# A change to a kernel

A Trainium2 kernel in raw Bass. Each change is traced through the code before it is run; then its result is given, and at the end why.

## The reference

~~~python
import numpy as np
import jax
import jax.numpy as jnp
def _softmax(x, axis=-1):
    return jax.nn.softmax(x, axis=axis)
def _gelu(x):
    return jax.nn.gelu(x, approximate=True)
def _silu(x):
    return jax.nn.silu(x)
def _sigmoid(x):
    return jax.nn.sigmoid(x)
def _layernorm(x, axis=-1, eps=1e-5):
    m = jnp.mean(x, axis=axis, keepdims=True)
    v = jnp.var(x, axis=axis, keepdims=True)
    return (x - m) / jnp.sqrt(v + eps)
def _scatter_add(tgt, idx, src, axis=0):
    return tgt.at[idx].add(src)
def _segment_sum(src, seg, n):
    return jax.ops.segment_sum(src, seg, n)
kernel_name = 'mk_adj_resnorm_d1_adj_64_16c427'
def setup_inputs(seed: int = 0):
    np.random.seed(seed)
    _w = jnp.asarray
    def _rec_inputs():
        import jax
        import jax.numpy as jnp
        _gk = jax.random.key(seed)
        x = -9.806e-05 + 1 * jax.random.normal(jax.random.fold_in(_gk, 1), (8192, 64), jnp.float32)
        _a = jax.random.bernoulli(jax.random.fold_in(_gk, 2), 0.00195312, (8192, 8192))
        _a = jnp.logical_or(_a, jnp.swapaxes(_a, -1, -2))
        _a = jnp.logical_or(_a, jnp.eye(8192, dtype=bool))
        _af = _a.astype(jnp.float32)
        adj = _af
        return x, adj
    x, adj = _rec_inputs()
    def _L0_gnn_setup():
        import jax, jax.numpy as jnp
        import numpy as np
        N, D_IN, D_OUT = (8192, 64, 64)
        MAX_NEIGH = 100
        DECAY = 0.5
        key = jax.random.key(seed)
        k1, k2, k3, k4 = jax.random.split(key, 4)
        stdv = 1.0 / np.sqrt(D_OUT)
        inputs = {'input': jax.random.normal(k1, (N, D_IN), dtype=jnp.float32), 'adj': jax.random.randint(k2, (N, N), 0, 2).astype(jnp.float32), 'weight': jax.random.uniform(k3, (D_IN, D_OUT), minval=-stdv, maxval=stdv, dtype=jnp.float32), 'bias': jax.random.uniform(k4, (D_OUT,), minval=-stdv, maxval=stdv, dtype=jnp.float32)}
        return inputs
    _L0_gnn_all = _L0_gnn_setup()
    _L0_gnn_in = {k: v for k, v in _L0_gnn_all.items() if k in ('weight', 'bias', )}
    del _L0_gnn_all
    return {
        "x": x,
        "adj": adj,
        "L0_gnn_weight": _L0_gnn_in["weight"],
        "L0_gnn_bias": _L0_gnn_in["bias"],
    }
def reference(x, adj, L0_gnn_weight, L0_gnn_bias):
    import jax
    import jax.numpy as jnp
    def _L0_gnn_ref(input, adj, weight, bias):
        import jax, jax.numpy as jnp
        import numpy as np
        N, D_IN, D_OUT = (8192, 64, 64)
        MAX_NEIGH = 100
        DECAY = 0.5
        support = input @ weight
        mask = (adj != 0).astype(support.dtype)
        rank = jnp.cumsum(mask, axis=1)
        deg = rank[:, -1:]
        k = jnp.minimum(deg, float(MAX_NEIGH))
        pos = rank - (deg - k)
        w = mask * jnp.where(pos > 0, DECAY ** (k - pos), 0.0)
        out = w @ support + bias
        return out
    x = _layernorm(x + _L0_gnn_ref(x, adj, L0_gnn_weight, L0_gnn_bias), axis=-1)
    return x
_drawn_inputs = setup_inputs
def setup_inputs(seed=0):
    import zlib
    import numpy as np
    out = dict(_drawn_inputs(seed))
    spreads = {}
    factors = {}
    for name, (base, spread) in spreads.items():
        noise = np.random.default_rng([zlib.crc32(name.encode()), seed]).standard_normal(out[name].shape)
        drawn = base * np.exp(spread * noise) if base else spread * noise
        out[name] = jnp.asarray(drawn.astype(out[name].dtype))
    for name, factor in factors.items():
        out[name] = (out[name] * factor).astype(out[name].dtype)
    return out
~~~

## The kernel

This version passes the check below.

~~~python
def bass_decayed_graph_layernorm(nc, x_columns, adj_blocks, weight, bias, out):
    from contextlib import ExitStack
    from concourse import mybir
    fp32, bf16, fp16 = mybir.dt.float32, mybir.dt.bfloat16, mybir.dt.float16
    u16, i32 = mybir.dt.uint16, mybir.dt.int32
    ALU = mybir.AluOpType
    ACT = mybir.ActivationFunctionType
    AX = mybir.AxisListType
    P = 128
    D, N = x_columns.shape
    GROUPS, BLOCKS, ROWS = adj_blocks.shape[1], adj_blocks.shape[3], adj_blocks.shape[4]
    CHAINS = 2
    CS = range(CHAINS)
    SLABS = N // (ROWS * CHAINS)
    PAIRS = N // P // 2
    STEPS = SLABS * PAIRS
    BANK = 512
    HALVES = ROWS // BANK
    TILES = ROWS // P
    HI, LO, OVER = 0, 1, 2
    UNITS = 4
    MASKS = 7
    X_BUFFERS = 2
    AHEAD = [6, 4, 2, 1]
    TWO = 2
    WINDOW = slice(96, 128)
    X_LOAD, X_MASK = 6, 12
    WTS = 4
    ADD_X, TURN = 2, (3, 4)
    NORM_FIRST, NORM_LAST = (6, 8), (8, 10)
    PARTS = 2
    assert PARTS * D == P
    MAX_NEIGH = 100
    OWN = 128
    START = 255
    SPENT = START - MAX_NEIGH
    ABSENT = OWN + SPENT
    ONE = (134 << 7) - 128
    SMALL = 127 - MAX_NEIGH
    TOP = 14
    BIAS, MANTISSA = 127, 23
    EPS = 1e-5
    HALF = N // 2
    PREP = BANK // D
    PREPS = N // P // PREP
    LEFT = 2 * PAIRS
    ADDED, TURNED, STATS, MOMENTS, VAR, CENTRED, SCALED = range(1, 8)
    NORM = SCALED
    CONSTS = 12
    LAST_ROW = 64 + P - 1 - 96
    with ExitStack() as ctx:
        def sb(name, shape, dt):
            return ctx.enter_context(nc.sbuf_tensor(name, shape, dt))
        def pb(name, shape, dt):
            return ctx.enter_context(nc.psum_tensor(name, shape, dt))
        def sem(name):
            return ctx.enter_context(nc.semaphore(name))
        adj_ring = [sb(f"adj_ring{r}", [P, BLOCKS, ROWS], fp32) for r in range(UNITS)]
        mask = [sb(f"mask{i}", [P, 2, CHAINS, ROWS], bf16) for i in range(MASKS)]
        left_adj = sb("left_adj", [P, ROWS], fp32)
        left = [sb(f"left{i}", [P, ROWS], bf16) for i in range(X_BUFFERS)]
        rows = [sb(f"rows{i}", [P, CHAINS, ROWS], bf16) for i in range(X_BUFFERS)]
        wts = [[sb(f"wts{c}_{i}", [P, ROWS], bf16) for i in range(WTS)] for c in CS]
        x_cols = sb("x_cols", [P, HALF], fp32)
        x_left = sb("x_left", [P, LEFT], fp32)
        w_sb = sb("w_sb", [P, D], fp32)
        largest = sb("largest", [P, PREPS + 1], fp32)
        largest_row = sb("largest_row", [P, 1], fp32)
        exponent = sb("exponent", [1, 4], fp32)
        scales = sb("scales", [P, 3], fp32)
        ident = sb("ident", [P, P], fp32)
        ones_f = sb("ones_f", [1, P], fp32)
        but_last = sb("but_last", [1, P], fp32)
        shift = sb("shift", [P, 1], fp32)
        first = sb("first", [P, ROWS], bf16)
        support = sb("support", [P, PAIRS, 2, PARTS, D], fp16)
        sup_left = sb("sup_left", [P, PARTS, D], fp16)
        count_hi = sb("count_hi", [P, P], bf16)
        count_lo = sb("count_lo", [P, P], bf16)
        count_all = sb("count_all", [P, P], bf16)
        count_left = [sb(f"count_left{c}", [P, P], bf16) for c in CS]
        count_rows = sb("count_rows", [P, P], bf16)
        bias_sb = sb("bias_sb", [P, 1], fp32)
        sums = [sb(f"sums{c}", [P, ROWS], fp32) for c in CS]
        sup_first = sums[CHAINS - 1][:, 0:PREP * D]
        y = [sb(f"y{c}", [P, TILES, D], fp32) for c in CS]
        halves = [sb(f"halves{c}", [P, TILES, 6], fp32) for c in CS]
        moments = [sb(f"moments{c}", [P, TILES, 2], fp32) for c in CS]
        var = [sb(f"var{c}", [P, TILES], fp32) for c in CS]
        inv = [sb(f"inv{c}", [P, TILES], fp32) for c in CS]
        minus_half = sb("minus_half", [P, TILES], fp32)
        result = [sb(f"result{c}", [P, TILES, D], fp32) for c in CS]
        count = [pb(f"count{c}", [P, ROWS], fp32) for c in CS]
        acc = [pb(f"acc{c}", [P, ROWS], fp32) for c in CS]
        prep_bank = [t[:, h * BANK:(h + 1) * BANK] for t in count + acc for h in range(HALVES)]
        turned, spread_scales = count[0][0:1, 0:P], count[0][:, P:P + 3]
        left_bank = count[0][0:LEFT, 2 * P:2 * P + D]
        prep_steps = [(quarter, b) for first in (0, 1) for b in (LO, HI) for quarter in (first, first + 2)]
        def of_step(s, part):
            quarter, b = prep_steps[s]
            return support[:, quarter * PREP:(quarter + 1) * PREP, b, part, :]
        def unscaled(s):
            return (prep_bank[s] if s else sup_first).rearrange("p (t d) -> p t d", d=D)
        def up_scale(s):
            return scales[:, 2:3]
        const_steps = sem("const_steps")
        consts_made = sem("consts_made")
        w_loaded = sem("w_loaded")
        cols_loaded = [sem(f"cols_loaded{h}") for h in range(2)]
        bias_loaded = sem("bias_loaded")
        x_left_made = sem("x_left_made")
        sup_summed = sem("sup_summed")
        left_summed = sem("left_summed")
        first_copied = sem("first_copied")
        scale_steps = sem("scale_steps")
        largest_found = sem("largest_found")
        turned_made = sem("turned_made")
        scales_spread = sem("scales_spread")
        scales_made = sem("scales_made")
        sup_upper = sem("sup_upper")
        sup_lower = sem("sup_lower")
        adj_loaded = [sem(f"adj_loaded{r}") for r in range(UNITS)]
        left_loaded = sem("left_loaded")
        mask_ready = [sem(f"mask_ready{c}") for c in CS]
        left_ready = sem("left_ready")
        carried = [sem(f"carried{c}") for c in CS]
        row_saved = [sem(f"row_saved{i}") for i in range(MASKS)]
        counted = [sem(f"counted{c}") for c in CS]
        wts_ready = [sem(f"wts_ready{c}") for c in CS]
        summed = [sem(f"summed{c}") for c in CS]
        sums_copied = [sem(f"sums_copied{c}") for c in CS]
        freed = [sem(f"freed{c}") for c in CS]
        turns_made = [sem(f"turns_made{c}") for c in CS]
        norm_steps = [sem(f"norm_steps{c}") for c in CS]
        inverted = [sem(f"inverted{c}") for c in CS]
        stored = [sem(f"stored{c}") for c in CS]
        stored_last = [sem(f"stored_last{c}") for c in CS]
        evictions = []
        for i in range(STEPS):
            evictions += [(LO, i), (HI, i)]
            if i > 0 and i % PAIRS == 0:
                evictions.append((OVER, i // PAIRS - 1))
        evictions.append((OVER, SLABS - 1))
        number = {what: e for e, what in enumerate(evictions)}
        def turning(e):
            b, i = evictions[e]
            return i % PAIRS if b == LO and i >= PAIRS and i % PAIRS in TURN else None
        def chains_of(e):
            return [c for c in CS if TURN[c] != turning(e)] + [c for c in CS if TURN[c] == turning(e)]
        carries = []
        for i in range(STEPS):
            carries.append(i)
            if i > 0 and i % PAIRS == 0:
                carries.append((OVER, i // PAIRS - 1))
        carries.append((OVER, SLABS - 1))
        carry_number = {what: k for k, what in enumerate(carries)}
        units = [(c, i, TWO) for i in range(0, STEPS - TWO, TWO) for c in CS]
        units += [(c, i, 1) for i in range(STEPS - TWO, STEPS) for c in CS]
        unit_of = {(c, i + k): (u, k) for u, (c, i, pairs) in enumerate(units) for k in range(pairs)}
        def compared_by(i):
            return min(STEPS, i + AHEAD[min(i // PAIRS, SLABS - 1)])
        def x_of(slab, c):
            part, first = divmod((c * SLABS + slab) * ROWS, HALF)
            return slice(part * D, (part + 1) * D), slice(first, first + ROWS)
        of_groups = adj_blocks.rearrange("s g p b r -> (s g) p b r")
        block = ctx.enter_context(nc.Block())
        @block.sync
        def _(sp):
            def load(u):
                c, i, pairs = units[u]
                if u >= UNITS:
                    c_before, i_before, pairs_before = units[u - UNITS]
                    sp.wait_ge(mask_ready[c_before], i_before + pairs_before)
                g, k = divmod(i, TWO)
                sp.dma_start(adj_ring[u % UNITS][:, 0:2 * pairs, :],
                             of_groups[c * SLABS * GROUPS + g, :, 2 * k:2 * (k + pairs), :])\
                  .then_inc(adj_loaded[u % UNITS], 16)
            def load_left(slab):
                if slab > 0:
                    sp.wait_ge(left_ready, slab)
                for c in CS:
                    for k in range(2):
                        for b, p in ((HI, P - 1), (LO, 0)):
                            sp.dma_start(left_adj[4 * c + 2 * k + b::8, :],
                                         adj_blocks[c * SLABS + slab, :, p, 2 * k + b, :])\
                              .then_inc(left_loaded, 16)
            for h in range(2):
                sp.dma_start(w_sb[h * D:(h + 1) * D, :], weight).then_inc(w_loaded, 16)
            sp.dma_start(x_cols[0:D, :], x_columns[:, 0:HALF]).then_inc(cols_loaded[0], 16)
            for u in range(UNITS):
                load(u)
            sp.dma_start(bias_sb[D:P, :], bias.rearrange("(d a) -> d a", a=1))\
              .then_inc(bias_loaded, 16)
            for u in range(UNITS, len(units)):
                load(u)
                if u % PAIRS == X_LOAD:
                    load_left(u // PAIRS)
            for c in CS:
                sp.wait_ge(norm_steps[c], SLABS * NORM)
                sp.dma_start(out[c * SLABS + SLABS - 1, :, :, :], result[c][:, :, :])\
                  .then_inc(stored_last[c], 16)
            for c in CS:
                sp.wait_ge(stored[c], (SLABS - 1) * 16)
                sp.wait_ge(stored_last[c], 16)
        @block.gpsimd
        def _(pool):
            def step(made):
                made.then_inc(const_steps, 1)
            for t in [count_hi, count_lo] + count_left:
                step(pool.memset(t[:, :], 0.0))
            step(pool.memset(count_all[:, :], -1.0))
            step(pool.memset(ident[:, :], 0.0))
            step(pool.memset(x_left[:, :], 0.0))
            step(pool.memset(but_last[:, :], 1.0))
            step(pool.memset(shift[:, :], -float(OWN * ABSENT)))
            step(pool.memset(first[:, :], 0.0))
            pool.wait_ge(const_steps, 10)
            for t, later in ((count_hi, 0), (count_lo, 1)):
                step(pool.affine_select(out=t[:, :], in_=t[:, :], compare_op=ALU.is_ge, fill=-1.0,
                                        base=later, pattern=[[1, P]], channel_multiplier=-1))
            pool.wait_ge(const_steps, 12)
            for t, later in ((count_hi, 0), (count_lo, 1)):
                step(pool.affine_select(out=t[:, :], in_=t[:, :], compare_op=ALU.not_equal,
                                        fill=float(OWN), base=-later, pattern=[[-1, P]],
                                        channel_multiplier=1))
            pool.wait_ge(const_steps, 14)
            pool.memset(count_hi[:, P - 1:P], 0.0).then_inc(consts_made, 1)
            pool.memset(count_lo[:, P - 1:P], -1.0 / OWN).then_inc(consts_made, 1)
            pool.memset(count_all[:, P - 1:P], -1.0 / OWN).then_inc(consts_made, 1)
            pool.memset(but_last[0:1, P - 1:P], 0.0).then_inc(consts_made, 1)
            pool.affine_select(out=ident[:, :], in_=ident[:, :], compare_op=ALU.not_equal, fill=1.0,
                               base=0, pattern=[[-1, P]], channel_multiplier=1).then_inc(consts_made, 1)
            pool.memset(ones_f[:, :], 1.0).then_inc(consts_made, 1)
            pool.memset(minus_half[:, :], -0.5).then_inc(consts_made, 1)
            pool.memset(bias_sb[0:D, :], 0.0).then_inc(consts_made, 1)
            pool.memset(sup_left[:, :, :], 0.0).then_inc(consts_made, 1)
            pool.memset(largest[:, PREPS:PREPS + 1], 0.0).then_inc(consts_made, 1)
            pool.affine_select(out=shift[:, :], in_=shift[:, :], compare_op=ALU.not_equal, fill=float(ONE),
                               base=1 - P, pattern=[[0, 1]], channel_multiplier=1).then_inc(consts_made, 1)
            pool.affine_select(out=first[:, :], in_=first[:, :], compare_op=ALU.not_equal, fill=float(START),
                               base=1 - P, pattern=[[0, ROWS]], channel_multiplier=1).then_inc(consts_made, 1)
            pool.wait_ge(consts_made, CONSTS)
            for h in range(2):
                pool.wait_ge(cols_loaded[h], 16)
                if h > 0:
                    pool.wait_ge(x_left_made, h)
                pool.tensor_copy(x_left[h * D:(h + 1) * D, h * PAIRS:(h + 1) * PAIRS]
                                 .rearrange("d (k a) -> d k a", a=2),
                                 x_cols[h * D:(h + 1) * D, :]
                                 .rearrange("d (k a) -> d k a", a=2 * P)[:, :, ::2 * P - 1])\
                    .then_inc(x_left_made, 1)
            pool.wait_ge(x_left_made, 2)
            step(pool.memset(count_rows[:, :], 0.0))
            steps = 15
            pool.wait_ge(const_steps, steps)
            def fill(at, value, base, pattern):
                step(pool.affine_select(out=at, in_=at, compare_op=ALU.not_equal, fill=value,
                                        base=base, pattern=pattern, channel_multiplier=1))
            def by_block(t, a):
                return t[:, 0:LEFT].rearrange("p (k a) -> p k a", a=a)
            for c in CS:
                own = by_block(count_left[c], 4)
                fill(own, OWN + 1.0, 5 - P - 4 * c, [[8, GROUPS], [1, 4]])
                steps += 1
                pool.wait_ge(const_steps, steps)
                fill(own[:, 1:GROUPS, 0], 1.0, 8 - P - 4 * c, [[8, GROUPS - 1]])
                steps += 1
                pool.wait_ge(const_steps, steps)
                fill(own[:, :, 2], 1.0, 6 - P - 4 * c, [[8, GROUPS]])
                steps += 1
                pool.wait_ge(const_steps, steps)
            by_pair = by_block(count_rows, 2)
            for at, value, base, pattern in ((by_pair[:, :, 1], -1.0, 1 - PAIRS, [[1, PAIRS]]),
                                             (by_pair[:, 1:PAIRS, 0], -1.0, 1 - PAIRS, [[1, PAIRS - 1]]),
                                             (by_pair[:, 0:1, 0], 1.0, -LAST_ROW, [[0, 1]])):
                fill(at, value, base, pattern)
                steps += 1
                pool.wait_ge(const_steps, steps)
            for t in rows:
                pool.memset(t[:, :, :], 0.0).then_inc(consts_made, 1)
            pool.wait_ge(consts_made, CONSTS + X_BUFFERS)
            def invert(slab, c):
                pool.wait_ge(norm_steps[c], slab * NORM + VAR)
                pool.tensor_tensor(inv[c][:, :], var[c][:, :], minus_half[:, :], ALU.pow)\
                    .then_inc(inverted[c], 1)
            def store(slab, c):
                pool.wait_ge(norm_steps[c], slab * NORM + SCALED)
                pool.dma_start(out[c * SLABS + slab, :, :, :], result[c][:, :, :])\
                    .then_inc(stored[c], 16)
            def save_row(i):
                slab, n = divmod(i, PAIRS)
                if n == 0 and slab >= X_BUFFERS:
                    for c in CS:
                        pool.wait_ge(counted[c], number[OVER, slab - X_BUFFERS] + 1)
                for c in CS:
                    pool.wait_ge(carried[c], carry_number[i] + 1)
                pool.dma_start(rows[slab % X_BUFFERS][n:n + 1, :, :],
                               mask[i % MASKS][P - 1:P, HI, :, :]).then_inc(row_saved[i % MASKS], 16)
            for i in range(STEPS):
                slab, n = divmod(i, PAIRS)
                save_row(i)
                for c in CS:
                    if slab > 0 and n == NORM_FIRST[c]:
                        invert(slab - 1, c)
                    if slab > 0 and n == NORM_LAST[c]:
                        store(slab - 1, c)
            for c in CS:
                invert(SLABS - 1, c)
        @block.scalar
        def _(act):
            act.dma_start(x_cols[D:P, :], x_columns[:, HALF:N]).then_inc(cols_loaded[1], 16)
            act.wait_ge(sup_summed, 1)
            act.activation(sup_first, prep_bank[0], ACT.Copy).then_inc(first_copied, 1)
            act.wait_ge(scales_made, 1)
            act.activation(of_step(0, 0), unscaled(0), ACT.Copy, scale=up_scale(0)).then_inc(sup_upper, 1)
            act.wait_ge(left_summed, 1)
            act.wait_ge(consts_made, CONSTS)
            act.activation(sup_left[0:LEFT, 0, :], left_bank, ACT.Copy, scale=scales[0:LEFT, 0:1])\
               .then_inc(sup_upper, 1)
            for s in range(1, PREPS):
                act.activation(of_step(s, 0), unscaled(s), ACT.Copy, scale=up_scale(s)).then_inc(sup_upper, 1)
            def weigh(e, c):
                b, i = evictions[e]
                act.wait_ge(counted[c], e + 1)
                if b == HI and i > 1 and i % PAIRS == 1:
                    act.wait_ge(freed[c], i // PAIRS)
                act.activation(wts[c][e % WTS][:, :].bitcast(u16), count[c][:, :], ACT.Relu,
                               bias=shift[:, 0:1], scale=float(OWN)).then_inc(wts_ready[c], 1)
            def copy_sums(slab, c):
                act.wait_ge(summed[c], slab + 1)
                if slab > 0:
                    act.wait_ge(turns_made[c], slab)
                else:
                    act.wait_ge(bias_loaded, 16)
                act.activation(sums[c][:, :], acc[c][:, :], ACT.Identity, bias=bias_sb[:, 0:1],
                               scale=scales[:, 1:2]).then_inc(sums_copied[c], 1)
            for e, (b, i) in enumerate(evictions):
                for c in chains_of(e):
                    weigh(e, c)
                if b == LO and i > 1 and i % PAIRS == 1:
                    for c in CS:
                        copy_sums(i // PAIRS - 1, c)
            for c in CS:
                copy_sums(SLABS - 1, c)
        @block.vector
        def _(dve):
            def compare(i, c):
                j, (u, k) = i % MASKS, unit_of[c, i]
                if i >= MASKS:
                    for d in CS:
                        dve.wait_ge(counted[d], number[HI, i - MASKS] + 1)
                    dve.wait_ge(row_saved[j], (i // MASKS) * 16)
                dve.wait_ge(adj_loaded[u % UNITS], (u // UNITS + 1) * 16)
                dve.tensor_scalar(mask[j][:, :, c, :], adj_ring[u % UNITS][:, 2 * k:2 * k + 2, :],
                                  0.0, None, ALU.not_equal).then_inc(mask_ready[c], 1)
            def compare_left(slab):
                dve.wait_ge(left_loaded, (slab + 1) * 128)
                if slab >= X_BUFFERS:
                    for c in CS:
                        dve.wait_ge(counted[c], number[OVER, slab - X_BUFFERS] + 1)
                dve.tensor_scalar(left[slab % X_BUFFERS][:, :], left_adj[:, :], 0.0, None,
                                  ALU.not_equal).then_inc(left_ready, 1)
            def carry(i, c):
                slab, n = divmod(i, PAIRS)
                rows_of_mask = mask[i % MASKS][WINDOW, HI, c, :]
                dve.wait_ge(mask_ready[c], i + 1)
                if n == 0:
                    dve.wait_ge(consts_made, CONSTS)
                    left_before = first[WINDOW, :]
                else:
                    e = number[LO, i - 1]
                    dve.wait_ge(wts_ready[c], e + 1)
                    left_before = wts[c][e % WTS][WINDOW, :]
                dve.tensor_tensor(rows_of_mask, rows_of_mask, left_before, ALU.subtract)\
                   .then_inc(carried[c], 1)
            def carry_last(slab, c):
                e = number[LO, (slab + 1) * PAIRS - 1]
                dve.wait_ge(wts_ready[c], e + 1)
                dve.wait_ge(consts_made, CONSTS + X_BUFFERS)
                dve.tensor_copy(rows[slab % X_BUFFERS][64:96, c, :], wts[c][e % WTS][WINDOW, :])\
                   .then_inc(carried[c], 1)
            def find_largest(s):
                dve.wait_ge(sup_summed, s + 1)
                if s == 0:
                    dve.wait_ge(first_copied, 1)
                dve.tensor_reduce(largest[:, s:s + 1], unscaled(s), AX.XY, ALU.max,
                                  apply_absolute_value=True).then_inc(scale_steps, 1)
            def find_largest_left():
                dve.wait_ge(left_summed, 1)
                dve.wait_ge(consts_made, CONSTS)
                dve.tensor_reduce(largest[0:LEFT, PREPS:PREPS + 1], left_bank, AX.X, ALU.max,
                                  apply_absolute_value=True).then_inc(scale_steps, 1)
            def find_scales():
                dve.wait_ge(scale_steps, PREPS + 1)
                dve.tensor_reduce(largest_row[:, :], largest[:, :], AX.X, ALU.max).then_inc(largest_found, 1)
                dve.wait_ge(turned_made, 1)
                dve.tensor_reduce(exponent[:, 0:1], turned, AX.X, ALU.max).then_inc(scale_steps, 1)
                dve.wait_ge(scale_steps, PREPS + 2)
                bits = exponent[:, :].bitcast(i32)
                dve.tensor_scalar(bits[:, 1:2], bits[:, 0:1], 255 << MANTISSA, None, ALU.bitwise_and)\
                   .then_inc(scale_steps, 1)
                dve.wait_ge(scale_steps, PREPS + 3)
                least = TOP << MANTISSA
                dve.tensor_scalar(bits[:, 3:4], bits[:, 1:2], float(least), float((SMALL - TOP) << MANTISSA),
                                  ALU.max, ALU.add).then_inc(scale_steps, 1)
                dve.wait_ge(scale_steps, PREPS + 4)
                dve.tensor_scalar(bits[:, 2:3], bits[:, 3:4], -1.0,
                                  float((2 * BIAS + SMALL) << MANTISSA), ALU.mult, ALU.add)\
                   .then_inc(scale_steps, 1)
                dve.wait_ge(scales_spread, 1)
                dve.tensor_copy(scales[:, :], spread_scales).then_inc(scales_made, 1)
            def lower(s):
                dve.wait_ge(sup_upper, s + 1 if s == 0 else s + 2)
                dve.scalar_tensor_tensor(out=of_step(s, 1), in0=unscaled(s), scalar=up_scale(s),
                                         in1=of_step(s, 0), op0=ALU.mult, op1=ALU.subtract)\
                   .then_inc(sup_lower, 1)
            def lower_left():
                dve.wait_ge(sup_upper, 2)
                dve.scalar_tensor_tensor(out=sup_left[0:LEFT, 1, :], in0=left_bank, scalar=scales[0:LEFT, 0:1],
                                         in1=sup_left[0:LEFT, 0, :], op0=ALU.mult, op1=ALU.subtract)\
                   .then_inc(sup_lower, 1)
            def add_x(slab, c):
                rows, cols = x_of(slab, c)
                dve.wait_ge(sums_copied[c], slab + 1)
                dve.tensor_tensor(sums[c][rows, :], sums[c][rows, :], x_cols[rows, cols], ALU.add)\
                   .then_inc(norm_steps[c], 1)
            def take_turned(slab, c):
                dve.wait_ge(turns_made[c], slab + 1)
                dve.tensor_reduce(y[c][:, :, :],
                                  count[c][:, :].rearrange("p (t s d) -> p t d s", s=PARTS, d=D), AX.X, ALU.add)\
                   .then_inc(norm_steps[c], 1)
            def norm_first(slab, c):
                dve.wait_ge(norm_steps[c], slab * NORM + TURNED)
                for t in range(TILES):
                    now = dve.bn_stats(halves[c][:, t, :], y[c][:, t, :])
                now.then_inc(norm_steps[c], 1)
                dve.wait_ge(norm_steps[c], slab * NORM + STATS)
                for t in range(TILES):
                    now = dve.bn_aggr(moments[c][:, t, :], halves[c][:, t, :])
                now.then_inc(norm_steps[c], 1)
                dve.wait_ge(norm_steps[c], slab * NORM + MOMENTS)
                dve.tensor_scalar(var[c][:, :], moments[c][:, :, 1], EPS, None, ALU.add)\
                   .then_inc(norm_steps[c], 1)
            def norm_last(slab, c):
                dve.wait_ge(norm_steps[c], slab * NORM + VAR)
                dve.tensor_tensor(y[c][:, :, :], y[c][:, :, :],
                                  moments[c][:, :, 0:1].broadcast_to([P, TILES, D]), ALU.subtract)\
                   .then_inc(norm_steps[c], 1)
                dve.wait_ge(norm_steps[c], slab * NORM + CENTRED)
                dve.wait_ge(inverted[c], slab + 1)
                if slab > 0:
                    dve.wait_ge(stored[c], slab * 16)
                dve.tensor_tensor(result[c][:, :, :], y[c][:, :, :],
                                  inv[c][:, :].rearrange("p (t a) -> p t a", a=1).broadcast_to([P, TILES, D]),
                                  ALU.mult).then_inc(norm_steps[c], 1)
            done = 0
            for s in range(PREPS):
                if s % 2 == 0:
                    compare(done // CHAINS, done % CHAINS)
                    done += 1
                find_largest(s)
            find_largest_left()
            find_scales()
            lower(0)
            lower_left()
            for s in range(1, PREPS):
                lower(s)
            while done < CHAINS * compared_by(0):
                compare(done // CHAINS, done % CHAINS)
                done += 1
            for i in range(STEPS):
                slab, n = divmod(i, PAIRS)
                for c in CS:
                    carry(i, c)
                    now = max(done, CHAINS * compared_by(i + 1)) if i + 1 < STEPS else done
                    upto = now if c == CHAINS - 1 else (done + now) // 2
                    while done < upto:
                        compare(done // CHAINS, done % CHAINS)
                        done += 1
                if n == X_MASK:
                    compare_left(slab)
                for c in CS:
                    if slab > 0 and n == 0:
                        carry_last(slab - 1, c)
                    if slab > 0 and n == ADD_X:
                        add_x(slab - 1, c)
                    if slab > 0 and n == TURN[c]:
                        take_turned(slab - 1, c)
                    if slab > 0 and n == NORM_FIRST[c]:
                        norm_first(slab - 1, c)
                    if slab > 0 and n == NORM_LAST[c]:
                        norm_last(slab - 1, c)
            for c in CS:
                carry_last(SLABS - 1, c)
            for c in CS:
                add_x(SLABS - 1, c)
            for c in CS:
                take_turned(SLABS - 1, c)
            for c in CS:
                norm_first(SLABS - 1, c)
            for c in CS:
                norm_last(SLABS - 1, c)
        @block.tensor
        def _(pe):
            mm = nc.tensor.matmul
            def halves_of(t):
                return [t[:, h * BANK:(h + 1) * BANK] for h in range(HALVES)]
            pe.wait_ge(w_loaded, 32)
            for h in range(2):
                pe.wait_ge(cols_loaded[h], 16)
            for s in range(0, PREPS, 2):
                for t in range(PREP):
                    for now in (s, s + 1):
                        quarter, b = prep_steps[now]
                        part, tile = divmod(N // P - 1 - 2 * (quarter * PREP + t) - b, HALF // P)
                        part = slice(part * D, (part + 1) * D)
                        from_column = tile * P + (1 if b == LO else 0)
                        last = mm(prep_bank[now][:, t * D:(t + 1) * D], x_cols[part, from_column:from_column + P],
                                  w_sb[part, :], start=True, stop=True)
                        if t == PREP - 1:
                            last.then_inc(sup_summed, 1)
            pe.wait_ge(x_left_made, 2)
            pe.wait_ge(first_copied, 1)
            pe.wait_ge(consts_made, CONSTS)
            mm(left_bank, x_left[:, :], w_sb[:, :], start=True, stop=True).then_inc(left_summed, 1)
            pe.wait_ge(largest_found, 1)
            nc.tensor.transpose(turned, largest_row[:, :], ident[:, :]).then_inc(turned_made, 1)
            pe.wait_ge(scale_steps, PREPS + 5)
            mm(spread_scales[:, 0:2], ones_f[:, :], exponent[:, 2:4], start=True, stop=True)
            mm(spread_scales[:, 2:3], but_last[:, :], exponent[:, 2:3], start=True, stop=True)\
                .then_inc(scales_spread, 1)
            def count_pair(i, c, b):
                m = mask[i % MASKS]
                counts = halves_of(count[c])
                if b == LO:
                    pe.wait_ge(mask_ready[c], i + 1)
                    for h in range(HALVES):
                        mm(counts[h], count_lo[:, :], m[:, LO, c, h * BANK:(h + 1) * BANK],
                           start=True, stop=False)
                    pe.wait_ge(carried[c], carry_number[i] + 1)
                for h in range(HALVES):
                    now = mm(counts[h], (count_all if b == LO else count_hi)[:, :],
                             m[:, HI, c, h * BANK:(h + 1) * BANK], start=b == HI, stop=True)
                now.then_inc(counted[c], 1)
            def count_left_over(slab, c):
                pe.wait_ge(left_ready, slab + 1)
                pe.wait_ge(carried[c], carry_number[OVER, slab] + 1)
                if c == 0:
                    for k in range(MASKS):
                        pe.wait_ge(row_saved[k], len(range(k, (slab + 1) * PAIRS, MASKS)) * 16)
                counts = halves_of(count[c])
                for h in range(HALVES):
                    mm(counts[h], count_left[c][:, :], left[slab % X_BUFFERS][:, h * BANK:(h + 1) * BANK],
                       start=True, stop=False)
                    now = mm(counts[h], count_rows[:, :], rows[slab % X_BUFFERS][:, c, h * BANK:(h + 1) * BANK],
                             start=False, stop=True)
                now.then_inc(counted[c], 1)
            def add_up(e, c):
                b, i = evictions[e]
                slab, n = (i, PAIRS) if b == OVER else divmod(i, PAIRS)
                if e == 0:
                    pe.wait_ge(sup_lower, PREPS + 1)
                first, last = b == LO and n == 0, b == OVER
                if first and slab > 0:
                    pe.wait_ge(sums_copied[c], slab)
                sup = sup_left[:, :, :] if b == OVER else support[:, n, b, :, :]
                sums_of = halves_of(acc[c])
                for h in range(HALVES):
                    now = mm(sums_of[h], sup.rearrange("p s d -> p (s d)"),
                             wts[c][e % WTS][:, h * BANK:(h + 1) * BANK],
                             start=first, stop=last, skip_group_check=True)
                if last:
                    now.then_inc(summed[c], 1)
                if first and slab > 0:
                    now.then_inc(freed[c], 1)
            def turn_sums(slab, c):
                pe.wait_ge(norm_steps[c], slab * NORM + ADDED)
                for t in range(TILES):
                    now = nc.tensor.transpose(count[c][:, t * P:(t + 1) * P], sums[c][:, t * P:(t + 1) * P],
                                              ident[:, :])
                now.then_inc(turns_made[c], 1)
            def added_after(e):
                b, i = evictions[e]
                if b == OVER:
                    return [] if i < SLABS - 1 else [e - 1]
                if i < PAIRS:
                    return [e - 1] if e > 0 else []
                slab, n = divmod(i, PAIRS)
                if (b, n) == (HI, 0):
                    return []
                if (b, n) == (HI, 1):
                    return [number[LO, i - 1], number[HI, i - 1], number[LO, i]]
                return [e - 1]
            pe.wait_ge(sup_lower, 5)
            for e, (b, i) in enumerate(evictions):
                slab, n = divmod(i, PAIRS)
                for c in CS:
                    if TURN[c] == turning(e):
                        pe.wait_ge(wts_ready[c], e)
                        turn_sums(slab - 1, c)
                for c in chains_of(e):
                    if e > 0:
                        pe.wait_ge(wts_ready[c], e)
                    if TURN[c] == turning(e):
                        pe.wait_ge(norm_steps[c], (slab - 1) * NORM + TURNED)
                    if b == OVER:
                        count_left_over(i, c)
                    else:
                        count_pair(i, c, b)
                    for k in added_after(e):
                        add_up(k, c)
            last = len(evictions) - 1
            for c in CS:
                pe.wait_ge(wts_ready[c], last + 1)
                add_up(last, c)
            for c in CS:
                turn_sums(SLABS - 1, c)
def kernel(**inputs):
    import concourse.bacc as bacc
    import numpy as np
    from concourse import mybir
    from concourse.bass_utils import run_bass_kernel_spmd
    P, GROUP, ROWS = 128, 4, 1024
    x, adj = np.asarray(inputs["x"]), np.asarray(inputs["adj"])
    n = x.shape[0]
    adj_blocks = adj.T.reshape(n // (P * GROUP), GROUP, P, n // ROWS, ROWS)[::-1, ::-1].transpose(3, 0, 2, 1, 4)
    laid_out = {
        "x_columns": x.T,
        "adj_blocks": adj_blocks,
        "weight": np.asarray(inputs["L0_gnn_weight"]),
        "bias": np.asarray(inputs["L0_gnn_bias"]),
    }
    nc = bacc.Bacc("TRN2", target_bir_lowering=False, num_devices=1)
    arrays, args = {}, []
    for name, a in laid_out.items():
        a = np.ascontiguousarray(a)
        arrays[f"in_{name}"] = a
        args.append(nc.dram_tensor(f"in_{name}", a.shape, mybir.dt.from_np(a.dtype), kind="ExternalInput").ap())
    out_shape = (n // ROWS, P, ROWS // P, x.shape[1])
    args.append(nc.dram_tensor("out_0", out_shape, mybir.dt.float32, kind="ExternalOutput").ap())
    bass_decayed_graph_layernorm(nc, *args)
    out = run_bass_kernel_spmd(nc, [arrays], core_ids=[0]).results[0]["out_0"]
    return np.ascontiguousarray(out.transpose(0, 2, 1, 3)).reshape(x.shape)
~~~

## The check

Each version is built for the chip and then run in the instruction-level simulator with its race detector on. The run must end, and the outputs must be finite and agree with the reference within bounds. A version can fail by a data race, a semaphore race, a deadlock, NaN or inf, wrong values, a read of memory that it has not written, or a refusal by the build. The simulator fills memory that was never written with NaN and refuses most reads of bytes that still belong to an earlier tile.

## Change 1, to the kernel above

~~~diff
--- before.py
+++ after.py
@@ -18,7 +18,7 @@
     HALVES = ROWS // BANK
     TILES = ROWS // P
     HI, LO, OVER = 0, 1, 2
-    UNITS = 4
+    UNITS = 8
     MASKS = 7
     X_BUFFERS = 2
     AHEAD = [6, 4, 2, 1]
@@ -55,7 +55,7 @@
             return ctx.enter_context(nc.psum_tensor(name, shape, dt))
         def sem(name):
             return ctx.enter_context(nc.semaphore(name))
-        adj_ring = [sb(f"adj_ring{r}", [P, BLOCKS, ROWS], fp32) for r in range(UNITS)]
+        adj_ring = [sb(f"adj_ring{r}", [P, BLOCKS // TWO, ROWS], fp32) for r in range(UNITS)]
         mask = [sb(f"mask{i}", [P, 2, CHAINS, ROWS], bf16) for i in range(MASKS)]
         left_adj = sb("left_adj", [P, ROWS], fp32)
         left = [sb(f"left{i}", [P, ROWS], bf16) for i in range(X_BUFFERS)]
@@ -154,9 +154,7 @@
                 carries.append((OVER, i // PAIRS - 1))
         carries.append((OVER, SLABS - 1))
         carry_number = {what: k for k, what in enumerate(carries)}
-        units = [(c, i, TWO) for i in range(0, STEPS - TWO, TWO) for c in CS]
-        units += [(c, i, 1) for i in range(STEPS - TWO, STEPS) for c in CS]
-        unit_of = {(c, i + k): (u, k) for u, (c, i, pairs) in enumerate(units) for k in range(pairs)}
+        units = [(c, i) for i in range(STEPS) for c in CS]
         def compared_by(i):
             return min(STEPS, i + AHEAD[min(i // PAIRS, SLABS - 1)])
         def x_of(slab, c):
@@ -167,13 +165,13 @@
         @block.sync
         def _(sp):
             def load(u):
-                c, i, pairs = units[u]
+                c, i = units[u]
                 if u >= UNITS:
-                    c_before, i_before, pairs_before = units[u - UNITS]
-                    sp.wait_ge(mask_ready[c_before], i_before + pairs_before)
+                    c_before, i_before = units[u - UNITS]
+                    sp.wait_ge(mask_ready[c_before], i_before + 1)
                 g, k = divmod(i, TWO)
-                sp.dma_start(adj_ring[u % UNITS][:, 0:2 * pairs, :],
-                             of_groups[c * SLABS * GROUPS + g, :, 2 * k:2 * (k + pairs), :])\
+                sp.dma_start(adj_ring[u % UNITS][:, :, :],
+                             of_groups[c * SLABS * GROUPS + g, :, 2 * k:2 * k + 2, :])\
                   .then_inc(adj_loaded[u % UNITS], 16)
             def load_left(slab):
                 if slab > 0:
@@ -193,8 +191,8 @@
               .then_inc(bias_loaded, 16)
             for u in range(UNITS, len(units)):
                 load(u)
-                if u % PAIRS == X_LOAD:
-                    load_left(u // PAIRS)
+                if u % (CHAINS * PAIRS) == X_LOAD:
+                    load_left(u // (CHAINS * PAIRS))
             for c in CS:
                 sp.wait_ge(norm_steps[c], SLABS * NORM)
                 sp.dma_start(out[c * SLABS + SLABS - 1, :, :, :], result[c][:, :, :])\
@@ -345,13 +343,13 @@
         @block.vector
         def _(dve):
             def compare(i, c):
-                j, (u, k) = i % MASKS, unit_of[c, i]
+                j, u = i % MASKS, i * CHAINS + c
                 if i >= MASKS:
                     for d in CS:
                         dve.wait_ge(counted[d], number[HI, i - MASKS] + 1)
                     dve.wait_ge(row_saved[j], (i // MASKS) * 16)
                 dve.wait_ge(adj_loaded[u % UNITS], (u // UNITS + 1) * 16)
-                dve.tensor_scalar(mask[j][:, :, c, :], adj_ring[u % UNITS][:, 2 * k:2 * k + 2, :],
+                dve.tensor_scalar(mask[j][:, :, c, :], adj_ring[u % UNITS][:, :, :],
                                   0.0, None, ALU.not_equal).then_inc(mask_ready[c], 1)
             def compare_left(slab):
                 dve.wait_ge(left_loaded, (slab + 1) * 128)
~~~

### Trace

**Step 1. The hunks.**
- `UNITS = 8` (was 4): number of `adj_ring` slots, number of `adj_loaded` semaphores, length of the first load loop, start of the second.
- `adj_ring` tiles: [128, 4, 1024] fp32 becomes [128, `BLOCKS // TWO`, 1024], that is [128, 2, 1024].
- `units`: the list of (c, i, pairs) becomes (c, i) for every step and chain. `unit_of` is removed.
- `load`: waits on `mask_ready[c_before]` at `i_before + 1`, and moves two blocks per DMA.
- The loop that calls `load_left`: its condition becomes `u % (CHAINS * PAIRS) == X_LOAD`.
- `compare`: `u = i * CHAINS + c`, and it reads the whole slot.

**Step 2. Constants.** N = 8192, ROWS = 1024 and CHAINS = 2, so SLABS = 4. PAIRS = 8192/128/2 = 32 and STEPS = 128. `adj_blocks` is [8, 16, 128, 4, 1024], so GROUPS = 16 and BLOCKS = 4. `units` now has 256 entries, and `units[u]` = (u % 2, u // 2).

**Step 3. Space and semaphores.** The ring took 4 × 4 × 4096 = 65536 bytes per partition. It now takes 8 × 2 × 4096 = 65536 bytes, so there is no growth. Four semaphores are added. Counting the `sem(...)` lines gives 17 before `adj_loaded`, 8 there and 33 after, 58 in all. The Trainium skill's overview gives 256 per NeuronCore, so neither budget is strained.

**Step 4. Does each load fetch the blocks that its compare expects?** For u = 0, (c, i) = (0, 0), so g = 0, k = 0 and blocks 0:2 of group 0 are fetched. For u = 3, (1, 1) gives g = 0, k = 1 and blocks 2:4 of group `1*64 + 0`. For u = 255, (1, 127) gives g = 63, k = 1 and row 64 + 63 = 127, the last of the 128 rows of `of_groups`. The source slice and the slot are both [128, 2, 1024]. In `compare(127, 1)`, u = 255 and the slot is 7. `tensor_scalar` reads [128, 2, 1024] fp32 and writes `mask[j][:, :, c, :]`, also [128, 2, 1024]. The data and shapes match those formerly reached through `2 * k:2 * k + 2`.

**Step 5. Can a slot be overwritten while it is being read, or its count be met by another load?** Load u = 8 is (0, 4), and its predecessor is `units[0]` = (0, 0). The wait is `mask_ready[0] >= 1`, which `compare(0, 0)` raises on completion. A middle load, u = 101, is (1, 50); its predecessor 93 is (1, 46) and the wait is `mask_ready[1] >= 47`. The last, u = 255, follows 247 = (1, 123) and waits for 124. `mask_ready[c]` is raised once per i, in order, on Vector. That compare itself waited for the full count of the previous load in the slot, so only one load per slot is in flight. `adj_loaded[5]` for u = 101 must reach (12 + 1)·16 = 208, and uses 5, 13, ..., 101 are 13 loads. Reuse of the ring is ordered.

**Step 6. The first loop.** Loads 0 to 7 go out without a wait, into eight distinct slots. The second loop is `for u in range(UNITS, len(units))`, hence u = 8 to 255.

**Step 7. Which values of u reach `load_left`?** In the passing code the loop began at u = 4 and the test was `u % 32 == 6`. It held at u = 6, 38, 70 and 102, giving slabs 0, 1, 2 and 3. Now the modulus is `CHAINS * PAIRS` = 64 and X_LOAD is still 6. The solutions are 6, 70, 134 and 198. The value 6 lies below the start of 8: unit 6 is issued by the first loop, which only says `load(u)`. The calls that remain are `load_left(1)` at u = 70, `load_left(2)` at 134 and `load_left(3)` at 198. Is slab 0 loaded elsewhere? `left_adj` is written only in `load_left`, and that function has no other call. So `load_left(0)` is never issued.

**Step 8. What waits for it?** `compare_left(0)` starts with `dve.wait_ge(left_loaded, (slab + 1) * 128)`, that is 128. One `load_left` issues 2 × 2 × 2 = 8 DMAs of 16, giving 128. The earliest now is `load_left(1)`, which begins with `sp.wait_ge(left_ready, slab)`, that is 1. `left_ready` is raised only by the `tensor_scalar` in `compare_left`, behind that same Vector wait. These two waits form a cycle.

**Step 9. How far do the queues get?** Vector calls `compare_left` at n == X_MASK = 12 of slab 0. In trip i = 12, `compared_by(13)` = 19, so 38 compares, units 0 to 37, come before it. They need loads up to u = 37. Load 37 waits on unit 29, already compared, so it can be issued. Vector's earlier waits on `counted` and `row_saved` reach at most step 18 - 7 = 11, which Tensor, Scalar and the row-saving DMAs can finish without any left-over data. Vector therefore arrives at `left_loaded >= 128` and stops.

SP continues through u = 45, whose predecessor is unit 37. Load 46 needs `units[38]` = (0, 19), so `mask_ready[0] >= 20`, while it stands at 19. SP stops there, before even reaching u = 70. Vector holds up SP, and the increment that Vector needs lies further down SP's stream. Scalar and Tensor use up the carried masks and then also wait: `carry(13, c)` comes after `compare_left` in Vector's order, so `carried[c]` stays at 13 and `count_pair(13, c, LO)` cannot finish.

**Step 10. Is there an earlier fault?** The startup path, `find_scales`, `lower` and the PSUM banks are untouched. `compare` keeps its waits for mask reuse. The carry still follows `mask_ready[c]`, and Tensor's second matmul of LO still follows `carried[c]`. No name is left over from `unit_of` or from three-part units: its printed uses in `load` and `compare` are both rewritten. Stale or unwritten `left_adj` is never read, because the wait guarding it does not pass.

**Step 11. Weighing.** Ring indexing, slot reuse, shapes and space all close. The missing slab 0 load is certain on every schedule, because it follows from Python loop bounds: 6 is not in range(8, 256). The forecast is a hang in slab 0, with Vector held on `left_loaded` at 128 and SP held on `mask_ready[0]` at 20, before any output is stored.

Verdict before the run: it deadlocks (chance of passing: 2 in 100).

### Result

The version deadlocked.

~~~text
DeadlockException: Deadlock detected!
simulate(): machine quiescent with 26 timeline(s) still parked — deadlock:
  core 0 I-1226: parked on SemWait { wait: SyncWait { sync_type: semaphore, id: 138, ant_name: Some("counted0"), wait_mode: sem_ge_imm, wait_value: Some(27), wait_reg: None }, receive_overhead_ns: 8 }
  core 0 I-141: parked on SemWait { wait: SyncWait { sync_type: semaphore, id: 126, ant_name: Some("mask_ready0"), wait_mode: sem_ge_imm, wait_value: Some(20), wait_reg: None }, receive_overhead_ns: 0 }
  core 0 I-2470: parked on SemWait { wait: SyncWait { sync_type: semaphore, id: 125, ant_name: Some("left_loaded"), wait_mode: sem_ge_imm, wait_value: Some(128), wait_reg: None }, receive_overhead_ns: 7 }
[cut]
~~~

## Trying a fix

Steps 7 to 9 found it. In the cut message, `left_loaded` 128 is Vector's wait, `mask_ready0` 20 SP's before load 46, `counted0` 27 Scalar's for eviction (LO, 13). Slab 0 needs its load call inside range(8, 256); step 6 is unit 12, so scale `X_LOAD` by `CHAINS`.

~~~diff
--- before.py
+++ after.py
@@ -192,5 +192,5 @@
             for u in range(UNITS, len(units)):
                 load(u)
-                if u % (CHAINS * PAIRS) == X_LOAD:
+                if u % (CHAINS * PAIRS) == CHAINS * X_LOAD:
                     load_left(u // (CHAINS * PAIRS))
             for c in CS:
~~~

The test now holds at u = 12, 76, 140 and 204, one call per slab. Load 12 needs only unit 4, compared before any left-over wait. The risk is SP stopping at u = 76 for `left_ready` 1, but `compare_left(0)` needs loads only up to 37, and later slabs keep a similar margin. Eight DMAs still give 128 per slab. Slot reuse already closes, so a hidden second fault looks unlikely. Chance of passing: 95 in 100.

The patched version passed the check.

The run confirms that no slab lacks its left-over load; the patched version was not run on a chip. The patch cures the fault: `CHAINS * X_LOAD` puts the calls back at steps 6, 38, 70 and 102, and the smaller ring units stay. It gives up no part of the change. A `load_left(0)` call ahead of the second load loop is another place for the missing call, not run.

## Why change 1 failed

The deciding rule comes from the code: a wait whose count is not yet met can end only if instructions that are in flight or can still be reached raise its semaphore to the count. Before the change the second loop started at `UNITS = 4`, so u = 6 lay inside it; after the change it starts at 8, and `load_left(0)` is never called. A chip would hang too (not run); the Trainium skill's page on debugging hangs lists unsatisfiable semaphore waits as a cause.

The trace in hindsight. The forecast of the trace was right. Step 7 decided it, and step 9 foresaw where SP and Vector would park. The passing run of the patched version bears out, for the simulator, what steps 3 to 5 hold about slot reuse, block indices and space, since it differs from the failing version only in the condition that calls `load_left`. Neither step 7 nor step 9 rested on left-out lines.

To carry over. When a ring's depth or the unit of a load changes and side work is triggered by a test such as `u % M == K` in a loop that starts at the ring depth, list the values of u that hit. Check that side work whose hit lies below the loop's start is issued elsewhere, and that every wait on that side work still has its increment.
